# A change to a kernel

A Trainium2 kernel in Tile. Each change is traced through the code before it is run; then its result is given, and at the end why.

## The inputs

The reference program's inputs, by name, type and shape:

~~~text
x: float32 [2, 56, 56, 256]
L0_conv_wq: float32 [256, 256]
L0_conv_bq: float32 [256]
L0_conv_wk: float32 [256, 256]
L0_conv_bk: float32 [256]
L0_conv_wv: float32 [256, 256]
L0_conv_bv: float32 [256]
L0_conv_rpb: float32 [8, 13, 13]
L1_attn_wq_w: float32 [256, 256]
L1_attn_wq_b: float32 [256]
L1_attn_wk_w: float32 [256, 256]
L1_attn_wk_b: float32 [256]
L1_attn_wv_w: float32 [256, 256]
L1_attn_wv_b: float32 [256]
L1_attn_wo_w: float32 [256, 256]
L1_attn_wo_b: float32 [256]
L1_attn_wg_w: float32 [1, 1024]
L1_attn_wg_b: float32 [1]
L1_attn_kv_norm_scale: float32 [1, 8, 1, 32, 32]
L1_attn_qk_norm_scale: float32 [1, 8, 1]
L1_ffn_gate_w: float32 [256, 8]
L1_ffn_gate_b: float32 [8]
L1_ffn_W1: float32 [8, 256, 512]
L1_ffn_b1: float32 [8, 512]
L1_ffn_W2: float32 [8, 512, 256]
L1_ffn_b2: float32 [8, 256]
~~~

## The kernel

This version passes the check below. Parts that the changes do not touch are left out, as marked.

~~~python
import math
from contextlib import ExitStack
from itertools import chain
import numpy as np
import concourse.bacc as bacc
import concourse.bass as bass
import concourse.tile as tile
from concourse import mybir
from concourse._compat import with_exitstack
from concourse.bass_utils import run_bass_kernel_spmd
from concourse.masks import make_identity
F32 = mybir.dt.float32
I32 = mybir.dt.int32
# ... lines 14 to 16 left out
AX = mybir.AxisListType
PSUM = bass.MemoryType.PSUM
DRAM = bass.MemoryType.DRAM
P = 128
NB = 2
IMG = 56
L = IMG * IMG
C = 256
NG = 2
HD = 32
NH = 8
WIN = 7
QT = 8
QN = QT * QT
FT = QT + WIN - 1
KR = FT // 2
KN = KR * FT
NT = IMG // QT
VC = NH * (HD + 1)
SAFE = 60.0
TT = 112
BLK = 448
BT = BLK // NB
NST = L // BT
NTI = BLK // TT
CH = 8
NCH = TT // CH
NE, FF = 8, 512
NF = FF // P
GN_EPS = 1e-5
# ... lines 47 to 49 left out
MASKED = 1e30
LOWEST = -3e38
SL = 256
RG = NB * L + SL
NX = (2 * NB * L - NE) // SL + NE
TOK, CWC = C, C + 1
ROW = C + 16
def sure(s):
    return max(0, -((NE * (SL - 1) - 2 * BLK * (s + 1)) // SL))
def most(s):
    return 2 * BLK * (s + 1) // SL
def window_start(i):
    half = WIN // 2
    return max(i - half, 0) + (IMG - i - half - 1 if i + half >= IMG else 0)
def frame(i):
    return min(max(i * QT - WIN // 2, 0), IMG - FT)
def edge(i, n):
    return 0 if i == 0 else 2 if i == n - 1 else 1
def constants():
    c = {}
    c["gavg"] = np.kron(np.eye(P // 8), np.full((8, 8), 1 / 8)).astype(np.float32)
    ind = np.zeros((P, NG, NB, 16), np.float32)
    for g in range(NG):
        for b in range(NB):
            for p in range(P):
                ind[p, g, b, b * NH + g * 4 + p // HD] = 1
# ... lines 76 to 86 left out
    c["cand"] = np.ascontiguousarray(np.broadcast_to(cand.astype(np.float32), (P, cand.size)))
    empty = np.zeros((P, ROW), np.float32)
    empty[:, TOK] = (NB * L + np.arange(P)).astype(np.int32).view(np.float32)
    c["empty"] = empty
    tok = np.zeros((TT, NST, NTI), np.int32)
    for s in range(NST):
        for i in range(NTI):
            b, j = divmod(i, NTI // NB)
            tok[:, s, i] = b * L + s * BT + j * TT + t
    c["tok"] = tok.reshape(TT, -1)
    c["fill"] = (np.arange(2)[None, :] * P + np.arange(P)[:, None]).astype(np.float32)
    return c
def spread_rpb(rpb):
    keys = np.full((3, 3, KN, NH // 2, 2, 2, QN), -MASKED, np.float32)
    queries = np.full((3, 3, QN, NH, FT * FT), -MASKED, np.float32)
    starts = (0, 1, NT - 1)
    q = np.arange(QT)
    for er, i in enumerate(starts):
        for ec, j in enumerate(starts):
            at = np.full((NH, FT, FT, QT, QT), -MASKED, np.float32)
            for a in q:
                qr = i * QT + a
                r0 = window_start(qr)
                for b in q:
                    qc = j * QT + b
                    c0 = window_start(qc)
                    at[
                        :, r0 - frame(i) : r0 - frame(i) + WIN, c0 - frame(j) : c0 - frame(j) + WIN, a, b
                    ] = rpb[:, r0 - qr + WIN - 1 : r0 - qr + 2 * WIN - 1, c0 - qc + WIN - 1 : c0 - qc + 2 * WIN - 1]
            at = at.reshape(NH, FT * FT, QN)
            queries[er, ec] = at.transpose(2, 0, 1)
            keys[er, ec] = at.reshape(NH // 2, 2, 2, KN, QN).transpose(3, 0, 2, 1, 4)
    return keys.reshape(9, KN, -1), queries.reshape(9, QN, -1)
@with_exitstack
def hybrid_kernel(ctx: ExitStack, tc: tile.TileContext, t: dict, out: bass.AP):
# ... lines 122 to 128 stand in the diff
    ident = const.tile([P, P], F32, name="ident")
    make_identity(nc, ident)
    def load(pool, name, shape, src, eng=None, dt=F32):
        dst = pool.tile(shape, dt, name=name)
        (eng or nc.sync).dma_start(out=dst, in_=src)
# ... lines 134 to 300 stand in the diff
        const, "bo1", [TT, C], t["L1_attn_wo_b"].unsqueeze(0).to_broadcast([TT, C])
    )
    ind = load(const, "ind", [P, NG, NB, 16], t["ind"].rearrange("p (g b m) -> p g b m", g=NG, b=NB))
    rep = load(const, "rep", [16, NG, NB, P], t["rep"].rearrange("m (g b p) -> m g b p", g=NG, b=NB))
    cmask = load(const, "cmask", [TT, NCH], t["cmask"])
    lower = load(const, "lower", [TT, NE, NE], t["lower"].rearrange("p (a b) -> p a b", a=NE))
    s_sb = load(
        const,
        "s_sb",
        [P, NG, HD],
        t["L1_attn_kv_norm_scale"].rearrange("o (g h) n d e -> (o h n d) g e", g=NG),
    )
    wg_sb = const.tile([P, HD], F32, name="wg_sb")
    for h in range(4):
        nc.sync.dma_start(
            out=wg_sb[h * HD : (h + 1) * HD, :],
            in_=t["L1_attn_wg_w"].rearrange("o (d e) -> (o d) e", d=HD),
        )
    qks = const.tile([NB * NH, 1], F32, name="qks")
    for b in range(NB):
        nc.sync.dma_start(
            out=qks[b * NH : (b + 1) * NH, :],
            in_=t["L1_attn_qk_norm_scale"].rearrange("o h n -> (o h) n"),
        )
    wgb = load(const, "wgb", [NB * NH, 1], t["L1_attn_wg_b"].unsqueeze(0).to_broadcast([NB * NH, 1]))
    gw = load(const, "gw", [P, NG, NE], t["L1_ffn_gate_w"].rearrange("(k p) e -> p k e", p=P))
    gb = load(const, "gb", [TT, NE], t["L1_ffn_gate_b"].unsqueeze(0).to_broadcast([TT, NE]))
    b2 = load(const, "b2", [NE, C], t["L1_ffn_b2"])
    before = load(const, "before", [TT, TT], t["before"])
    cand = load(const, "cand", [P, 8 * NE + NX + NE], t["cand"])
    c_row, c_exp, c_num, c_num1 = (
        cand[:, i * 2 * NE : (i + 1) * 2 * NE].rearrange("p (e i) -> p e i", e=NE) for i in range(4)
    )
    c_pos, c_e = cand[:, 8 * NE : 8 * NE + NX], cand[:, 8 * NE + NX :]
    empty = load(const, "empty", [P, ROW], t["empty"])
    tok = load(const, "tok", [TT, NST * NTI], t["tok"], dt=I32)
    fill = load(const, "fill", [P, 2], t["fill"])
    every = const.tile([TT, P], F32, name="every")
    nc.gpsimd.memset(every, 1.0)
    one8 = const.tile([P, NE], F32, name="one8")
    nc.gpsimd.memset(one8, 1.0)
    l_row = const.tile([P, NX], F32, name="l_row")
    nc.vector.memset(l_row, float(NE * RG))
    l_exp = const.tile([P, NX], F32, name="l_exp")
    nc.vector.memset(l_exp, 0.0)
    for u in range(SL // P):
        nc.gpsimd.dma_start(out=xs_d[NE * RG + u * P : NE * RG + (u + 1) * P, :], in_=empty)
    sbd = const.tile([P, NG, 4, HD], F32, name="sbd")
    wbd = const.tile([P, NG, 4, HD], F32, name="wbd")
    nc.gpsimd.memset(sbd, 0.0)
    nc.gpsimd.memset(wbd, 0.0)
    for h in range(4):
        rows = slice(h * HD, (h + 1) * HD)
        nc.gpsimd.tensor_copy(sbd[rows, :, h, :], s_sb[rows])
        nc.gpsimd.tensor_tensor(
            wbd[rows, :, h, :],
            s_sb[rows],
            wg_sb[rows].unsqueeze(1).to_broadcast([HD, NG, HD]),
            ALU.mult,
# ... lines 360 to 398 stand in the diff
        xo = pool.tile([P, C], F32, tag="xo", name="xo")
        nc.vector.tensor_tensor(
            xo.rearrange("p (h d) -> p h d", h=NH),
            po[:, :, :HD],
            den.unsqueeze(2).to_broadcast([P, NH, HD]),
            ALU.mult,
# ... lines 405 to 493 stand in the diff
                    g, h = divmod(hh, 4)
                    hp = slice(h * HD, (h + 1) * HD)
                    bias = p2.tile([QN, FT * FT], F32, tag="bias", name="bias")
                    nc.sync.dma_start(
                        out=bias, in_=t["rpb_q"][kind, :, hh * FT * FT : (hh + 1) * FT * FT]
                    )
                    for b in range(NB):
                        ps = ps_s.tile([QN, FT * FT], F32, tag="ps", name="ps")
                        for k in range(2):
                            nc.tensor.matmul(
                                ps[:, k * KN : (k + 1) * KN],
                                lhsT=qb[hp, g, h % 2, b, :],
                                rhs=keys(i, j, k, b, hp, g),
                                start=True,
                                stop=True,
                            )
                        sc = p2.tile([QN, FT * FT], F32, tag="sc", name="sc")
                        nc.vector.tensor_tensor(sc, ps, bias, ALU.add)
                        high = p2.tile([QN, 1], F32, tag="high", name="high")
                        nc.vector.tensor_reduce(high, sc, AX.X, ALU.max, negate=True)
                        nc.scalar.activation(sc, sc, AF.Exp, bias=high)
                        for k in range(2):
                            pt = ps_t.tile([P, QN], F32, tag="pt", name="pt")
                            nc.tensor.transpose(
                                pt[:KN], sc[:, k * KN : (k + 1) * KN], ident[:QN, :QN]
                            )
                            pT = p2.tile([P, QN], F32, tag=f"pT{k}", name="pT")
                            nc.vector.tensor_copy(pT[:KN], pt[:KN])
                            nc.tensor.matmul(
                                po[b * QN : (b + 1) * QN, hh, :],
                                lhsT=pT[:KN],
                                rhs=vw[:KN, b, k, hh * (HD + 1) : (hh + 1) * (HD + 1)],
                                start=k == 0,
                                stop=k == 1,
                            )
                finish(p2, i, j, po, xq)
    l0.close()
    with (
        tc.tile_pool(name="l1", bufs=1) as p1,
        tc.tile_pool(name="l2", bufs=2) as p2,
        tc.tile_pool(name="l_mm", bufs=2, space=PSUM) as ps_m,
        tc.tile_pool(name="l_pu", bufs=2, space=PSUM) as ps_u,
        tc.tile_pool(name="l_acc", bufs=1, space=PSUM) as ps_a,
        tc.tile_pool(name="l_h", bufs=2, space=PSUM) as ps_h,
    ):
        NHB = NB * NH
# ... lines 540 to 552 left out
        for n in range(NG):
            qh = p1.tile([P, 4, BLK], F32, name=f"qh{n}")
            nc.gpsimd.memset(qh, 0.0)
            qhs.append(qh)
        def norm_T(x, tag, pool, xn=None):
            st = p2.tile([TT, NTI, 6], F32, tag="lst", name="lst")
            mv = p2.tile([TT, NTI, 2], F32, tag="lmv", name="lmv")
            for i in range(NTI):
                nc.vector.bn_stats(st[:, i, :], x[:, i, :])
                nc.vector.bn_aggr(mv[:, i, :], st[:, i, :])
            rs = p2.tile([TT, NTI], F32, tag="lrs", name="lrs")
            nc.vector.tensor_scalar_add(rs, mv[:, :, 1], LN_EPS)
            nc.scalar.activation(rs, rs, AF.Sqrt)
            nc.vector.reciprocal(rs, rs)
            xT = pool.tile([P, NG, BLK], F32, tag=tag, name=tag)
            if xn is None:
                xn = p1.tile([TT, NTI, C], F32, tag="xn", name="xn")
            yield
            for i in range(NTI):
                nc.vector.tensor_scalar(
                    xn[:, i, :C],
                    x[:, i, :],
                    mv[:, i, 0:1],
                    rs[:, i : i + 1],
                    ALU.subtract,
                    ALU.mult,
                )
            for g in range(NG):
                pt = ps_m.tile([P, NTI, TT], F32, tag="mm", name="pt_x")
                for i in range(NTI):
                    nc.tensor.transpose(
                        pt[:, i, :], xn[:, i, g * P : (g + 1) * P], ident[:TT, :TT]
                    )
                nc.scalar.copy(xT[:, g, :], pt.rearrange("p i t -> p (i t)"))
                yield
            return xT
        def before_pairs(s):
            nonlocal m_prev, s_prev, g_prev
            x = p2.tile([TT, NTI, C], F32, tag="x", name="x_acc")
# ... lines 592 to 598 left out
            yield
            xT = yield from norm_T(x, "xT_a", p1)
            nc.gpsimd.tensor_tensor(
                x, x, bo1.unsqueeze(1).to_broadcast([TT, NTI, C]), ALU.add
            )
            q, k, v = (
                p2.tile([P, NG, BLK], F32, tag=n, name=n) for n in ("q", "k", "v")
            )
            pd = p1.tile([P, 4, NG, BLK], F32, tag="pd", name="pd")
            for w, bias, o in ((wk1, bk1, k), (wv1, bv1, v), (wq1, bq1, q)):
                for g in range(NG):
                    ps = ps_m.tile([P, BLK], F32, tag="mm", name="p_qkv")
                    for kk in range(NG):
                        nc.tensor.matmul(
                            ps,
                            lhsT=w[:, kk, g * P : (g + 1) * P],
                            rhs=xT[:, kk, :],
# ... lines 616 to 618 left out
                    bg = bias[:, g : g + 1]
                    nc.scalar.activation(o[:, g, :], ps, AF.Identity, bias=bg)
                    if o is q:
                        nc.vector.scalar_tensor_tensor(
                            pd[:, 0, g, :], ps, bg, k[:, g, :], ALU.add, ALU.mult
                        )
                    else:
                        nc.scalar.activation(
                            pd[:, 1 if o is k else 2, g, :], ps, AF.Square, bias=bg
                        )
                    yield
            for g in range(NG):
                ps = ps_m.tile([P, BLK], F32, tag="mm", name="p_u")
                nc.tensor.matmul(
                    ps,
# ... lines 634 to 638 left out
                nc.vector.tensor_tensor(pd[:, 3, g, :], ps, k[:, g, :], ALU.mult)
                yield
            ps = ps_m.tile([P, BT], F32, tag="mm", name="p_sum")
            at = 0
            for g in range(NG):
                for b in range(NB):
                    for n in range(4):
                        nc.tensor.matmul(
                            ps[n * HD : n * HD + NHB, :],
                            lhsT=ind[:, g, b, :],
                            rhs=pd[:, n, g, b * BT : (b + 1) * BT],
                            start=at == 0,
                            stop=at == NB * NG - 1,
                        )
                    at += 1
            row = [NHB, BT]
            def part(n):
                return ps[n * HD : n * HD + NHB, :]
            sim = p1.tile(row, F32, tag="sim", name="sim")
            nc.vector.tensor_scalar_mul(sim, part(0), qks)
            rk = p1.tile(row, F32, tag="rk", name="rk")
            rv = p1.tile(row, F32, tag="rv", name="rv")
            nc.scalar.activation(rk, part(1), AF.Sqrt)
            nc.scalar.activation(rv, part(2), AF.Sqrt)
            nc.vector.tensor_scalar_max(rk, rk, NORM_MIN)
            nc.vector.scalar_tensor_tensor(rk, rv, NORM_MIN, rk, ALU.max, ALU.mult)
            nc.vector.reciprocal(rk, rk)
            gl = p2.tile(row, F32, tag="gl", name="gl")
            nc.vector.tensor_tensor(gl, part(3), rk, ALU.mult)
            yield
# ... lines 669 to 673 left out
            em = p1.tile([NHB, 2, BT], F32, tag="em", name="em")
            nc.vector.tensor_sub(em[:, 0, :], m[:, :BT], m[:, 1:])
            nc.vector.tensor_sub(em[:, 1, :], sim, m[:, 1:])
            nc.scalar.activation(em, em, AF.Exp)
            yield
            nc.vector.tensor_scalar(gl, gl, wgb, 0.0, ALU.add, ALU.max)
# ... lines 680 to 682 left out
            nc.vector.tensor_tensor_scan(
                gs, ones, gl, g_prev[:, BT - 1 : BT], ALU.mult, ALU.add
            )
            g_prev = gs
            yield
            ss = p2.tile(row, F32, tag="s", name="ss")
            nc.vector.tensor_tensor_scan(
                ss, em[:, 0, :], em[:, 1, :], s_prev[:, BT - 1 : BT], ALU.mult, ALU.add
            )
            m_prev, s_prev = m, ss
            yield
            w = p1.tile(row, F32, tag="w", name="w")
            nc.vector.tensor_scalar_add(w, ss, EPS)
            nc.vector.reciprocal(w, w)
            nc.vector.tensor_mul(w, w, em[:, 1, :])
            cf = p2.tile(row, F32, tag="cf", name="cf")
            nc.scalar.activation(cf, w, AF.Exp, scale=-1.0)
            yield
            gd = p1.tile(row, F32, tag="gd", name="gd")
            nc.vector.tensor_scalar_add(gd, gs, EPS)
            nc.vector.reciprocal(gd, gd)
            nc.vector.tensor_mul(gl, gl, rk)
            yield
            nc.vector.tensor_scalar_add(cf, cf, 1.0)
            nc.vector.reciprocal(cf, cf)
            nc.vector.tensor_mul(cf, cf, w)
            nc.vector.scalar_tensor_tensor(cf, cf, 1.0, gd, ALU.add, ALU.mult)
            yield
            ready[s] = x, q, k, v, gl, cf
        def attention(s):
            x, q, k, v, gl, cf = ready.pop(s)
            def spread(row, g):
                ps = ps_m.tile([P, BLK], F32, tag="mm", name="p_rep")
                for b in range(NB):
                    nc.tensor.matmul(
                        ps[:, b * BT : (b + 1) * BT],
# ... lines 719 to 723 left out
                return ps
            for g in range(NG):
                vg, kg, qg, qh = v[:, g, :], k[:, g, :], q[:, g, :], qhs[g]
                for h in range(4):
                    hp = slice(h * HD, (h + 1) * HD)
                    nc.scalar.copy(qh[hp, h, :], qg[hp])
                nc.vector.tensor_tensor(vg, spread(gl, g), vg, ALU.mult)
                pt = ps_m.tile([TT, NTI, P], F32, tag="mm", name="p_vt")
                for i in range(NTI):
                    nc.tensor.transpose(pt[:, i, :], vg[:, i * TT : (i + 1) * TT], ident)
                vt = p1.tile([TT, NTI, P], F32, tag="vt", name="vt")
                nc.scalar.copy(vt, pt)
                yield
                pt = ps_m.tile([TT, NTI, P], F32, tag="mm", name="p_kt")
                for i in range(NTI):
                    nc.tensor.transpose(pt[:, i, :], kg[:, i * TT : (i + 1) * TT], ident)
                km = p1.tile([TT, NTI, 4, NCH, HD], F32, tag="km", name="km")
                for c in range(NCH):
# ... lines 742 to 747 left out
                    if c % 3 == 2:
                        yield
                own = p1.tile([P, BLK], F32, tag="own", name="own")
                def pairs(n, m0, m):
                    half = n // 2
                    qc, vc, kc, oc = (
                        a.rearrange("p (c t) -> p c t", t=n) for a in (qg, vg, kg, own)
                    )
                    nc_ = BLK // n
                    shape = [P, nc_, half, half]
                    qv = p2.tile([P, BLK // n * half * half], F32, tag=f"qv{n}", name="qv")
                    qv4 = qv.rearrange("p (c t s) -> p c t s", t=half, s=half)
                    nc.gpsimd.tensor_tensor(
                        qv4,
                        qc[:, :, half:].unsqueeze(3).to_broadcast(shape),
                        vc[:, :, :half].unsqueeze(2).to_broadcast(shape),
                        ALU.mult,
                    )
                    step = max(1, nc_ * half * half // BLK)
                    cs = nc_ // step
                    for j in range(step):
                        w = cs * half * half
                        pu = ps_u.tile([P, BLK], F32, tag="pu", name="pu")
# ... lines 771 to 777 left out
                        nc.vector.tensor_tensor(
                            qv4[:, j * cs : (j + 1) * cs],
                            pu[:, :w].rearrange("p (c t s) -> p c t s", t=half, s=half),
                            kc[:, j * cs : (j + 1) * cs, :half]
                            .unsqueeze(2)
                            .to_broadcast([P, cs, half, half]),
                            ALU.mult,
                        )
                        yield
                    if half == 1:
                        add = qv.rearrange("p (c t) -> p c t", t=1)
                    else:
                        add = p1.tile([P, nc_, half], F32, tag="add", name="add")
                        nc.vector.tensor_reduce(add, qv4, AX.X, ALU.add)
                    nc.vector.tensor_add(oc[:, :, half:], oc[:, :, half:], add)
                    yield
                qv = p1.tile([P, BLK], F32, tag="qv1", name="qv")
                nc.gpsimd.tensor_tensor(qv, qg, vg, ALU.mult)
                pu = ps_u.tile([P, BLK], F32, tag="pu", name="pu")
# ... lines 797 to 803 left out
                nc.vector.tensor_tensor(own, pu, kg, ALU.mult)
                yield
                for n in (2, 4, 8):
                    yield from pairs(n, n // 2, n // 2)
                far = ps_a.tile([P, BLK], F32, tag="far", name="far")
                near = ps_a.tile([P, 4, TT], F32, tag="near", name="near")
                for i in range(NTI):
                    b = i // (NTI // NB)
                    pz = ps_m.tile([P, NCH, HD], F32, tag="mm", name="p_z")
                    for h in range(4):
                        hp = slice(h * HD, (h + 1) * HD)
# ... lines 815 to 855 left out
                    for h in range(4):
                        hp = slice(h * HD, (h + 1) * HD)
                        cols = slice(i * TT + CH, (i + 1) * TT)
# ... lines 859 to 868 left out
            for i in range(NTI):
                ps = ps_m.tile([TT, C], F32, tag="mm", name="p_out")
# ... lines 871 to 881 left out
        def route(s, x):
            nonlocal n_prev, c_prev, at_prev
            xs = p2.tile([TT, NTI, ROW], F32, tag="xs", name="xs")
            nc.gpsimd.memset(xs[:, :, CWC + NE :], 0.0)
            xT = yield from norm_T(x, "xT_f", p1, xs)
# ... lines 887 to 953 left out
            slot = p2.tile([TT, NTI, NE], F32, tag="slot", name="slot")
# ... lines 955 to 961 left out
            rows = p2.tile([TT, 2, NTI], F32, tag="rows", name="rows")
# ... lines 963 to 989 left out
            for i in range(NTI):
                ps = ps_m.tile([TT, C], F32, tag="mm", name="p_b2")
# ... lines 992 to 1001 left out
        def listed(s):
# ... lines 1003 to 1021 left out
            if hi > lo:
                at = p2.tile([P, NE], F32, tag="at", name="at")
# ... lines 1024 to 1028 left out
                some = p1.tile(small, F32, tag="some", name="some")
# ... lines 1030 to 1047 left out
                wide = [P, hi - lo, 2 * NE]
# ... lines 1049 to 1056 left out
                add = p1.tile([P, hi - lo], F32, tag="add", name="add")
# ... lines 1058 to 1097 left out
        def expert(j, xg, wj):
# ... lines 1099 to 1108 left out
            xT = p2.tile([P, NG, SL], F32, tag="xT_g", name="xT_g")
# ... lines 1110 to 1171 left out
        def together(main, *others):
            going = [[gen, n, 0] for gen, n in others]
# ... lines 1174 to 1184 left out
        for s in range(NST):
# ... lines 1186 to 1189 left out
            if tiles:
                turns = len(tiles) * (1 + NF + SL // P)
# ... lines 1192 to 1198 left out
        tiles = range(sure(NST - 2), sure(NST - 1))
        for _ in experts(tiles, numbers(tiles[0], tiles[-1] + 1)):
# ... lines 1201 to 1221 left out
        tiles = range(sure(NST - 1), NX)
        for _ in experts(tiles, numbers(tiles[0], NX)):
# ... lines 1224 to 1274 left out
~~~

## The check

Each version is built for the chip and then run in the instruction-level simulator with its race detector on. The run must end, and the outputs must be finite and agree with the reference within bounds. A version can fail by a data race, a semaphore race, a deadlock, NaN or inf, wrong values, a read of memory that it has not written, or a refusal by the build. The simulator fills memory that was never written with NaN and refuses most reads of bytes that still belong to an earlier tile. Tile gives a tile its slot at its first write; tiles of one tag take their slots in the order in which the code first writes them, while other ready work may be reordered; a deadlock over slots is found when the kernel is built.

## Change 1, to the kernel above

~~~diff
--- before.py
+++ after.py
@@ -122,7 +122,7 @@
     nc = tc.nc
     const = ctx.enter_context(tc.tile_pool(name="const", bufs=1))
     dram = ctx.enter_context(tc.tile_pool(name="dram", bufs=1, space=DRAM))
-    q_d = dram.tile([NB, C, L], F32, name="q_d")
+    q_d = [dram.tile([NB, C, BLK], F32, name=f"q_d{i}") for i in range(NT)]
     v_d = dram.tile([NB, IMG, IMG, VC], F32, name="v_d")
     x1_d = dram.tile([NB, IMG, IMG, C], F32, name="x1_d")
     xs_d = dram.tile([NE * RG + SL, ROW], F32, name="xs_d")
@@ -134,167 +134,6 @@
         return dst
     def load_wT(pool, name):
         return load(pool, name, [P, NG, C], t[name].rearrange("(k p) o -> p k o", p=P))
-    l0 = ExitStack()
-    kp = l0.enter_context(tc.tile_pool(name="l0_k", bufs=1))
-    kc = kp.tile([P, NG, NB, NT, IMG * FT], F32, name="kc")
-    top = kp.tile([P, 3, NG, NB * (L // BLK)], F32, name="top")
-    nc.vector.memset(top, 0.0)
-    with (
-        tc.tile_pool(name="gn", bufs=1) as gp,
-        tc.tile_pool(name="gn_ev", bufs=3) as ev,
-        tc.tile_pool(name="gn_ps", bufs=4, space=PSUM) as pp,
-        tc.tile_pool(name="gn_ps1", bufs=1, space=PSUM) as pp1,
-    ):
-        xT = gp.tile([P, NB, NG, L], F32, name="xT")
-        for b in range(NB):
-            for g in range(NG):
-                (nc.sync if g == 0 else nc.scalar).dma_start(
-                    out=xT[:, b, g, :], in_=t["xT"][b, g * P : (g + 1) * P, :]
-                )
-        gavg = load(gp, "gavg", [P, P], t["gavg"])
-        wq, wk, wv = (load_wT(gp, f"L0_w{n}T") for n in "qkv")
-        bq = load(gp, "bq", [P, NG], t["L0_bqP"])
-        bk = load(gp, "bk", [P, NG], t["L0_bkP"])
-        bv = load(gp, "bv", [TT, C], t["L0_conv_bv"].unsqueeze(0).to_broadcast([TT, C]))
-        values = []
-        for n in range(3):
-            o = gp.tile([TT, BLK // TT, NH, HD + 1], F32, name=f"values{n}")
-            nc.gpsimd.memset(o, 1.0)
-            values.append(o)
-        nst = L // BLK
-        st = gp.tile([P, NB * NG, nst, 6], F32, name="st")
-        mv = gp.tile([P, NB * NG, 2], F32, name="mv")
-        for b in range(NB):
-            for g in range(NG):
-                for i in range(nst):
-                    nc.vector.bn_stats(
-                        st[:, b * NG + g, i, :], xT[:, b, g, i * BLK : (i + 1) * BLK]
-                    )
-                nc.vector.bn_aggr(
-                    mv[:, b * NG + g, :],
-                    st[:, b * NG + g].rearrange("p i s -> p (i s)"),
-                )
-        nbg = NB * NG
-        chm = gp.tile([P, nbg], F32, name="chm")
-        nc.vector.tensor_copy(chm, mv[:, :, 0])
-        pm = pp1.tile([P, nbg], F32, name="pm")
-        nc.tensor.matmul(pm, lhsT=gavg, rhs=chm, start=True, stop=True)
-        gm = gp.tile([P, nbg], F32, name="gm")
-        nc.vector.tensor_copy(gm, pm)
-        dm = gp.tile([P, nbg], F32, name="dm")
-        nc.vector.tensor_sub(dm, chm, gm)
-        nc.vector.tensor_mul(dm, dm, dm)
-        nc.vector.tensor_add(dm, dm, mv[:, :, 1])
-        pv = pp1.tile([P, nbg], F32, name="pv")
-        nc.tensor.matmul(pv, lhsT=gavg, rhs=dm, start=True, stop=True)
-        gr = gp.tile([P, nbg], F32, name="gr")
-        nc.vector.tensor_scalar_add(gr, pv, GN_EPS)
-        nc.scalar.activation(gr, gr, AF.Sqrt)
-        nc.vector.reciprocal(gr, gr)
-        for b in range(NB):
-            for i in range(nst):
-                cols = slice(i * BLK, (i + 1) * BLK)
-                for g in range(NG):
-                    j = b * NG + g
-                    nc.vector.tensor_scalar(
-                        xT[:, b, g, cols],
-                        xT[:, b, g, cols],
-                        gm[:, j : j + 1],
-                        gr[:, j : j + 1],
-                        ALU.subtract,
-                        ALU.mult,
-                    )
-                for w, bias, what in ((wq, bq, "q"), (wk, bk, "k")):
-                    for g in range(NG):
-                        ps = pp.tile([P, BLK], F32, tag="pj", name=f"p{what}")
-                        for k in range(NG):
-                            nc.tensor.matmul(
-                                ps,
-                                lhsT=w[:, k, g * P : (g + 1) * P],
-                                rhs=xT[:, b, k, cols],
-                                start=k == 0,
-                                stop=k == NG - 1,
-                            )
-                        at = b * nst + i
-                        if what == "q":
-                            o = ev.tile([P, BLK], F32, tag="evq", name="evq")
-                            nc.vector.tensor_scalar(
-                                o.rearrange("p (q r c) -> p r q c", q=NT, r=QT),
-                                ps.rearrange("p (r q c) -> p r q c", q=NT, r=QT),
-                                bias[:, g : g + 1],
-                                1.0 / math.sqrt(HD),
-                                ALU.add,
-                                ALU.mult,
-                            )
-                            nc.sync.dma_start(
-                                out=q_d[b, g * P : (g + 1) * P, cols], in_=o
-                            )
-                            nc.vector.tensor_reduce(
-                                top[:, 0, g, at : at + 1], o, AX.X, ALU.max, apply_absolute_value=True
-                            )
-                            continue
-                        kv = kc[:, g, b, :, i * QT * FT : (i + 1) * QT * FT].rearrange(
-                            "p q (r c) -> p q r c", c=FT
-                        )
-                        pk = ps.rearrange("p (r c) -> p r c", c=IMG)
-                        for j in range(NT):
-                            f = frame(j)
-                            nc.scalar.activation(
-                                kv[:, j], pk[:, :, f : f + FT], AF.Identity, bias=bias[:, g : g + 1]
-                            )
-                        nc.vector.tensor_reduce(
-                            top[:, 1, g, at : at + 1], ps, AX.X, ALU.max, apply_absolute_value=True
-                        )
-                o = values[(b * nst + i) % len(values)]
-                for j in range(BLK // TT):
-                    ps = pp.tile([TT, C], F32, tag="pj", name="pvv")
-                    tok = slice(i * BLK + j * TT, i * BLK + (j + 1) * TT)
-                    for k in range(NG):
-                        nc.tensor.matmul(
-                            ps,
-                            lhsT=xT[:, b, k, tok],
-                            rhs=wv[:, k, :],
-                            start=k == 0,
-                            stop=k == NG - 1,
-                        )
-                    nc.vector.tensor_tensor(
-                        o[:, j, :, :HD],
-                        ps.rearrange("p (h d) -> p h d", h=NH),
-                        bv.rearrange("p (h d) -> p h d", h=NH),
-                        ALU.add,
-                    )
-                nc.sync.dma_start(
-                    out=v_d[b]
-                    .rearrange("r c e -> (r c) e")[cols]
-                    .rearrange("(j p) e -> p j e", p=TT),
-                    in_=o.rearrange("p j h d -> p j (h d)"),
-                )
-        nc.vector.tensor_reduce(
-            top[:NH, 2, 0, 0:1],
-            load(gp, "rp", [NH, (2 * WIN - 1) ** 2], t["L0_conv_rpb"].rearrange("h r c -> h (r c)")),
-            AX.X,
-            ALU.max,
-            apply_absolute_value=True,
-        )
-        tops = gp.tile([P, 3, NG], F32, name="tops")
-        nc.vector.tensor_reduce(tops, top, AX.X, ALU.max)
-        bka = gp.tile([P, NG], F32, name="bka")
-        nc.vector.tensor_reduce(bka, bk.unsqueeze(2), AX.X, ALU.max, apply_absolute_value=True)
-        nc.vector.tensor_add(tops[:, 1, :], tops[:, 1, :], bka)
-        nc.vector.tensor_mul(tops[:, 0, :], tops[:, 0, :], tops[:, 1, :])
-        pf = pp1.tile([1, 3, P], F32, name="pf")
-        for n, of in enumerate((tops[:, 0, 0:1], tops[:, 0, 1:2], tops[:, 2, 0:1])):
-            nc.tensor.matmul(pf[:, n, :], lhsT=of, rhs=ident, start=True, stop=True)
-        qk = gp.tile([1, NH], F32, name="qk")
-        nc.vector.tensor_reduce(
-            qk, pf[:, :NG, :].rearrange("o g (h d) -> o (g h) d", d=HD), AX.X, ALU.add
-        )
-        mx = gp.tile([1, 2], F32, name="mx")
-        nc.vector.tensor_reduce(mx[:, 0:1], qk, AX.X, ALU.max)
-        nc.vector.tensor_reduce(mx[:, 1:2], pf[:, NG, :], AX.X, ALU.max)
-        nc.vector.tensor_add(mx[:, 0:1], mx[:, 0:1], mx[:, 1:2])
-        safe = kp.tile([1, 1], I32, name="safe")
-        nc.vector.tensor_single_scalar(safe, mx[:, 0:1], SAFE, ALU.is_lt)
     wq1, wk1, wv1, wo1 = (load_wT(const, f"L1_w{n}T") for n in "qkvo")
     bq1, bk1, bv1 = (load(const, f"b{n}1", [P, NG], t[f"L1_b{n}P"]) for n in "qkv")
     bo1 = load(
@@ -360,39 +199,41 @@
         )
     ones = const.tile([NB * NH, BT], F32, name="ones")
     nc.gpsimd.memset(ones, 1.0)
-    qp = l0.enter_context(tc.tile_pool(name="l0_q", bufs=1))
+    l0 = ExitStack()
+    kp = l0.enter_context(tc.tile_pool(name="l0", bufs=1))
+    kc = kp.tile([P, NG, NB, NT, IMG * FT], F32, name="kc")
     qbs = []
     for n in range(2):
-        qb = qp.tile([P, NG, 2, NB, BLK], F32, name=f"qb{n}")
+        qb = kp.tile([P, NG, 2, NB, BLK], F32, name=f"qb{n}")
         nc.gpsimd.memset(qb, 0.0)
         qbs.append(qb)
-    def tile_rows(pool):
-        for i in range(NT):
-            qb = qbs[i % 2]
-            for g in range(NG):
-                for h in range(4):
-                    hp = slice(h * HD, (h + 1) * HD)
-                    nc.sync.dma_start(
-                        out=qb[hp, g, h % 2],
-                        in_=q_d[:, g * P + h * HD : g * P + (h + 1) * HD, i * BLK : (i + 1) * BLK].rearrange(
-                            "b p l -> p b l"
-                        ),
-                    )
-            for j in range(NT):
-                vw = pool.tile([P, NB, 2, VC], F32, tag="vw", name="vw")
-                xq = pool.tile([P, C], F32, tag="xq", name="xq")
-                for b in range(NB):
-                    for k in range(2):
-                        r = frame(i) + k * KR
-                        nc.sync.dma_start(
-                            out=vw[:KN, b, k, :],
-                            in_=v_d[b, r : r + KR, frame(j) : frame(j) + FT, :],
-                        )
-                    nc.sync.dma_start(
-                        out=xq[b * QN : (b + 1) * QN, :],
-                        in_=t["x"][b, i * QT : (i + 1) * QT, j * QT : (j + 1) * QT, :],
-                    )
-                yield i, j, qb[:, :, :, :, j * QN : (j + 1) * QN], vw, xq
+    top = kp.tile([P, 3, NG, NB * NT], F32, name="top")
+    nc.vector.memset(top, 0.0)
+    safe = kp.tile([1, 1], I32, name="safe")
+    def tile_loads(pool, i, j):
+        vw = pool.tile([P, NB, 2, VC], F32, tag="vw", name="vw")
+        xq = pool.tile([P, C], F32, tag="xq", name="xq")
+        for b in range(NB):
+            for k in range(2):
+                r = frame(i) + k * KR
+                nc.sync.dma_start(
+                    out=vw[:KN, b, k, :],
+                    in_=v_d[b, r : r + KR, frame(j) : frame(j) + FT, :],
+                )
+            nc.sync.dma_start(
+                out=xq[b * QN : (b + 1) * QN, :],
+                in_=t["x"][b, i * QT : (i + 1) * QT, j * QT : (j + 1) * QT, :],
+            )
+        return vw, xq
+    def q_loads(i):
+        qb = qbs[i % 2]
+        for g in range(NG):
+            for h in range(4):
+                hp = slice(h * HD, (h + 1) * HD)
+                nc.sync.dma_start(
+                    out=qb[hp, g, h % 2],
+                    in_=q_d[i][:, g * P + h * HD : g * P + (h + 1) * HD, :].rearrange("b p l -> p b l"),
+                )
     def finish(pool, i, j, po, xq):
         den = pool.tile([P, NH], F32, tag="den", name="den")
         nc.vector.reciprocal(den, po[:, :, HD])
@@ -405,89 +246,261 @@
         )
         nc.gpsimd.tensor_tensor(xo, xo, xq, ALU.add)
         for b in range(NB):
-            nc.sync.dma_start(
+            nc.gpsimd.dma_start(
                 out=x1_d[b, i * QT : (i + 1) * QT, j * QT : (j + 1) * QT, :],
                 in_=xo[b * QN : (b + 1) * QN, :],
             )
     def keys(i, j, k, b, rows, g):
         at = (frame(i) + k * KR) * FT
         return kc[rows, g, b, j, at : at + KN]
+    with (
+        tc.tile_pool(name="na1", bufs=1) as p1,
+        tc.tile_pool(name="na2", bufs=2) as p2,
+        tc.tile_pool(name="na3", bufs=3) as p3,
+        tc.tile_pool(name="na_pj", bufs=2, space=PSUM) as ps_p,
+        tc.tile_pool(name="na_sc", bufs=2, space=PSUM) as ps_s,
+        tc.tile_pool(name="na_po", bufs=2, space=PSUM) as ps_o,
+    ):
+        nbg = NB * NG
+        st = p1.tile([P, nbg, NT, 6], F32, name="st")
+        mv = p1.tile([P, nbg, 2], F32, name="mv")
+        def strip(i):
+            xs = p2.tile([P, NB, NG, BLK], F32, tag="xs", name="xs")
+            for b in range(NB):
+                for g in range(NG):
+                    (nc.sync if g == 0 else nc.scalar).dma_start(
+                        out=xs[:, b, g, :],
+                        in_=t["xT"][b, g * P : (g + 1) * P, i * BLK : (i + 1) * BLK],
+                    )
+            return xs
+        kept = {}
+        for i in (*range(2, NT), 0, 1):
+            xs = strip(i)
+            for b in range(NB):
+                for g in range(NG):
+                    nc.vector.bn_stats(st[:, b * NG + g, i, :], xs[:, b, g, :])
+            if i < 2:
+                kept[i] = xs
+        gavg = load(p1, "gavg", [P, P], t["gavg"])
+        wq, wk, wv = (load_wT(p1, f"L0_w{n}T") for n in "qkv")
+        bq = load(p1, "bq", [P, NG], t["L0_bqP"])
+        bk = load(p1, "bk", [P, NG], t["L0_bkP"])
+        bv = load(p1, "bv", [TT, C], t["L0_conv_bv"].unsqueeze(0).to_broadcast([TT, C]))
+        values = []
+        for n in range(2):
+            o = p1.tile([TT, 2, NH, HD + 1], F32, name=f"values{n}")
+            nc.gpsimd.memset(o, 1.0)
+            values.append(o)
+        for j in range(nbg):
+            nc.vector.bn_aggr(mv[:, j, :], st[:, j].rearrange("p i s -> p (i s)"))
+        chm = p1.tile([P, nbg], F32, name="chm")
+        nc.vector.tensor_copy(chm, mv[:, :, 0])
+        pm = ps_p.tile([P, nbg], F32, tag="pj", name="pm")
+        nc.tensor.matmul(pm, lhsT=gavg, rhs=chm, start=True, stop=True)
+        gm = p1.tile([P, nbg], F32, name="gm")
+        nc.vector.tensor_copy(gm, pm)
+        dm = p1.tile([P, nbg], F32, name="dm")
+        nc.vector.tensor_sub(dm, chm, gm)
+        nc.vector.tensor_mul(dm, dm, dm)
+        nc.vector.tensor_add(dm, dm, mv[:, :, 1])
+        pv = ps_p.tile([P, nbg], F32, tag="pj", name="pv")
+        nc.tensor.matmul(pv, lhsT=gavg, rhs=dm, start=True, stop=True)
+        gr = p1.tile([P, nbg], F32, name="gr")
+        nc.vector.tensor_scalar_add(gr, pv, GN_EPS)
+        nc.scalar.activation(gr, gr, AF.Sqrt)
+        nc.vector.reciprocal(gr, gr)
+        def project(i):
+            xs = kept.pop(i) if i in kept else strip(i)
+            for b in range(NB):
+                for g in range(NG):
+                    j = b * NG + g
+                    nc.vector.tensor_scalar(
+                        xs[:, b, g, :],
+                        xs[:, b, g, :],
+                        gm[:, j : j + 1],
+                        gr[:, j : j + 1],
+                        ALU.subtract,
+                        ALU.mult,
+                    )
+                yield
+            for b in range(NB):
+                for w, bias, what in ((wk, bk, "k"), (wq, bq, "q")):
+                    for g in range(NG):
+                        ps = ps_p.tile([P, BLK], F32, tag="pj", name=f"p{what}")
+                        for k in range(NG):
+                            nc.tensor.matmul(
+                                ps,
+                                lhsT=w[:, k, g * P : (g + 1) * P],
+                                rhs=xs[:, b, k, :],
+                                start=k == 0,
+                                stop=k == NG - 1,
+                            )
+                        at = b * NT + i
+                        if what == "q":
+                            o = p2.tile([P, BLK], F32, tag="evq", name="evq")
+                            nc.vector.tensor_scalar(
+                                o.rearrange("p (q r c) -> p r q c", q=NT, r=QT),
+                                ps.rearrange("p (r q c) -> p r q c", q=NT, r=QT),
+                                bias[:, g : g + 1],
+                                1.0 / math.sqrt(HD),
+                                ALU.add,
+                                ALU.mult,
+                            )
+                            nc.gpsimd.dma_start(out=q_d[i][b, g * P : (g + 1) * P, :], in_=o)
+                            nc.vector.tensor_reduce(
+                                top[:, 0, g, at : at + 1], o, AX.X, ALU.max, apply_absolute_value=True
+                            )
+                            yield
+                            continue
+                        kv = kc[:, g, b, :, i * QT * FT : (i + 1) * QT * FT].rearrange(
+                            "p q (r c) -> p q r c", c=FT
+                        )
+                        pk = ps.rearrange("p (r c) -> p r c", c=IMG)
+                        for j in range(NT):
+                            f = frame(j)
+                            nc.scalar.activation(
+                                kv[:, j], pk[:, :, f : f + FT], AF.Identity, bias=bias[:, g : g + 1]
+                            )
+                        nc.vector.tensor_reduce(
+                            top[:, 1, g, at : at + 1], ps, AX.X, ALU.max, apply_absolute_value=True
+                        )
+                        yield
+                for j in range(NTI):
+                    o = values[j // 2]
+                    ps = ps_p.tile([TT, C], F32, tag="pj", name="pvv")
+                    for k in range(NG):
+                        nc.tensor.matmul(
+                            ps,
+                            lhsT=xs[:, b, k, j * TT : (j + 1) * TT],
+                            rhs=wv[:, k, :],
+                            start=k == 0,
+                            stop=k == NG - 1,
+                        )
+                    nc.vector.tensor_tensor(
+                        o[:, j % 2, :, :HD],
+                        ps.rearrange("p (h d) -> p h d", h=NH),
+                        bv.rearrange("p (h d) -> p h d", h=NH),
+                        ALU.add,
+                    )
+                    if j % 2:
+                        tok = slice(i * BLK + (j - 1) * TT, i * BLK + (j + 1) * TT)
+                        nc.gpsimd.dma_start(
+                            out=v_d[b]
+                            .rearrange("r c e -> (r c) e")[tok]
+                            .rearrange("(j p) e -> p j e", p=TT),
+                            in_=o.rearrange("p j h d -> p j (h d)"),
+                        )
+                        yield
+        tables = {}
+        def scores(i, j, g, qb):
+            kind = edge(i, NT), edge(j, NT)
+            if kind not in tables:
+                bias = p1.tile([P, NG, 2, 2 * 2 * QN], F32, tag=f"bias{kind[1]}", name="bias")
+                nc.sync.dma_start(
+                    out=bias[:KN],
+                    in_=t["rpb_k"][kind[0] * 3 + kind[1]].rearrange("k (g p c) -> k g p c", g=NG, p=2),
+                )
+                tables[kind] = bias
+            sc = ps_s.tile([P, 2, NB, 2, 2, QN], F32, tag="sc", name="sc")
+            for b in range(NB):
+                for k in range(2):
+                    for p in range(2):
+                        rows = slice(p * 2 * HD, (p + 1) * 2 * HD)
+                        nc.tensor.matmul(
+                            sc[:KN, p, b, k],
+                            lhsT=keys(i, j, k, b, rows, g),
+                            rhs=qb[rows, g, :, b, j * QN : (j + 1) * QN],
+                            start=True,
+                            stop=True,
+                        )
+            wide = [KN, 2, NB, 2 * 2 * QN]
+            ex = p3.tile([P, 2, NB, 2 * 2 * QN], F32, tag="ex", name="ex")
+            nc.vector.tensor_tensor(
+                ex[:KN],
+                sc[:KN].rearrange("n p b k h q -> n p b (k h q)"),
+                tables[kind][:KN, g].unsqueeze(2).to_broadcast(wide),
+                ALU.add,
+            )
+            nc.scalar.activation(ex[:KN], ex[:KN], AF.Exp)
+            return ex.rearrange("n p b (k h q) -> n p b k h q", k=2, h=2)
+        def context(ex, g, vw, po):
+            for p in range(2):
+                for h in range(2):
+                    hh = g * 4 + p * 2 + h
+                    for k in range(2):
+                        for b in range(NB):
+                            nc.tensor.matmul(
+                                po[b * QN : (b + 1) * QN, hh, :],
+                                lhsT=ex[:KN, p, b, k, h, :],
+                                rhs=vw[:KN, b, k, hh * (HD + 1) : (hh + 1) * (HD + 1)],
+                                start=k == 0,
+                                stop=k == 1,
+                            )
+        under_way = []
+        def advance(left):
+            while len(under_way) > left:
+                i, j, g, ex, vw, xq, po = under_way.pop(0)
+                context(ex, g, vw, po)
+                if g == NG - 1:
+                    finish(p2, i, j, po, xq)
+        turns = 0
+        for i in range(2):
+            turns = sum(1 for _ in project(i))
+        for i in range(NT):
+            going, done = project(i + 2) if i + 2 < NT else iter(()), 0
+            q_loads(i)
+            for j in range(NT):
+                vw, xq = tile_loads(p3, i, j)
+                po = ps_o.tile([P, NH, HD + 1], F32, tag="po", name="po")
+                for g in range(NG):
+                    ex = scores(i, j, g, qbs[i % 2])
+                    under_way.append((i, j, g, ex, vw, xq, po))
+                    advance(2)
+                    while done * NT * NG < (j * NG + g + 1) * turns and next(going, 0) is None:
+                        done += 1
+            for _ in going:
+                pass
+        advance(0)
+        nc.vector.tensor_reduce(
+            top[:NH, 2, 0, 0:1],
+            load(p1, "rp", [NH, (2 * WIN - 1) ** 2], t["L0_conv_rpb"].rearrange("h r c -> h (r c)")),
+            AX.X,
+            ALU.max,
+            apply_absolute_value=True,
+        )
+        tops = p1.tile([P, 3, NG], F32, name="tops")
+        nc.vector.tensor_reduce(tops, top, AX.X, ALU.max)
+        bka = p1.tile([P, NG], F32, name="bka")
+        nc.vector.tensor_reduce(bka, bk.unsqueeze(2), AX.X, ALU.max, apply_absolute_value=True)
+        nc.vector.tensor_add(tops[:, 1, :], tops[:, 1, :], bka)
+        nc.vector.tensor_mul(tops[:, 0, :], tops[:, 0, :], tops[:, 1, :])
+        pf = ps_p.tile([1, 3, P], F32, tag="pj", name="pf")
+        for n, of in enumerate((tops[:, 0, 0:1], tops[:, 0, 1:2], tops[:, 2, 0:1])):
+            nc.tensor.matmul(pf[:, n, :], lhsT=of, rhs=ident, start=True, stop=True)
+        qk = p1.tile([1, NH], F32, name="qk")
+        nc.vector.tensor_reduce(
+            qk, pf[:, :NG, :].rearrange("o g (h d) -> o (g h) d", d=HD), AX.X, ALU.add
+        )
+        mx = p1.tile([1, 2], F32, name="mx")
+        nc.vector.tensor_reduce(mx[:, 0:1], qk, AX.X, ALU.max)
+        nc.vector.tensor_reduce(mx[:, 1:2], pf[:, NG, :], AX.X, ALU.max)
+        nc.vector.tensor_add(mx[:, 0:1], mx[:, 0:1], mx[:, 1:2])
+        nc.vector.tensor_single_scalar(safe, mx[:, 0:1], SAFE, ALU.is_lt)
     flag = nc.values_load(
         safe, min_val=0, max_val=1, skip_runtime_bounds_check_because="the result of a comparison"
     )
-    with tc.If(flag > 0) as fast:
-        with (
-            tc.tile_pool(name="na", bufs=2) as p2,
-            tc.tile_pool(name="na3", bufs=3) as p3,
-            tc.tile_pool(name="na_sc", bufs=3, space=PSUM) as ps_s,
-            tc.tile_pool(name="na_po", bufs=2, space=PSUM) as ps_o,
-        ):
-            tables = {}
-            def scores(i, j, g, qb):
-                kind = edge(i, NT), edge(j, NT)
-                if kind not in tables:
-                    bias = p2.tile([P, NG, 2, 2 * 2 * QN], F32, tag=f"bias{kind[1]}", name="bias")
-                    nc.sync.dma_start(
-                        out=bias[:KN], in_=t["rpb_k"][kind[0] * 3 + kind[1]].rearrange("k (g p c) -> k g p c", g=NG, p=2)
-                    )
-                    tables[kind] = bias
-                sc = ps_s.tile([P, 2, NB, 2, 2, QN], F32, tag="sc", name="sc")
-                for b in range(NB):
-                    for k in range(2):
-                        for p in range(2):
-                            rows = slice(p * 2 * HD, (p + 1) * 2 * HD)
-                            nc.tensor.matmul(
-                                sc[:KN, p, b, k],
-                                lhsT=keys(i, j, k, b, rows, g),
-                                rhs=qb[rows, g, :, b, :],
-                                start=True,
-                                stop=True,
-                            )
-                wide = [KN, 2, NB, 2 * 2 * QN]
-                ex = p3.tile([P, 2, NB, 2 * 2 * QN], F32, tag="ex", name="ex")
-                nc.vector.tensor_tensor(
-                    ex[:KN],
-                    sc[:KN].rearrange("n p b k h q -> n p b (k h q)"),
-                    tables[kind][:KN, g].unsqueeze(2).to_broadcast(wide),
-                    ALU.add,
-                )
-                nc.scalar.activation(ex[:KN], ex[:KN], AF.Exp)
-                return ex.rearrange("n p b (k h q) -> n p b k h q", k=2, h=2)
-            def context(ex, g, vw, po):
-                for p in range(2):
-                    for h in range(2):
-                        hh = g * 4 + p * 2 + h
-                        for k in range(2):
-                            for b in range(NB):
-                                nc.tensor.matmul(
-                                    po[b * QN : (b + 1) * QN, hh, :],
-                                    lhsT=ex[:KN, p, b, k, h, :],
-                                    rhs=vw[:KN, b, k, hh * (HD + 1) : (hh + 1) * (HD + 1)],
-                                    start=k == 0,
-                                    stop=k == 1,
-                                )
-            under_way = []
-            def advance(left):
-                while len(under_way) > left:
-                    i, j, g, ex, vw, xq, po = under_way.pop(0)
-                    context(ex, g, vw, po)
-                    if g == NG - 1:
-                        finish(p2, i, j, po, xq)
-            for i, j, qb, vw, xq in tile_rows(p3):
-                po = ps_o.tile([P, NH, HD + 1], F32, tag="po", name="po")
-                for g in range(NG):
-                    ex = scores(i, j, g, qb)
-                    under_way.append((i, j, g, ex, vw, xq, po))
-                    advance(2)
-            advance(0)
-    with fast.Else():
+    with tc.If(flag == 0):
         with (
             tc.tile_pool(name="ns", bufs=2) as p2,
             tc.tile_pool(name="ns_sc", bufs=2, space=PSUM) as ps_s,
             tc.tile_pool(name="ns_pt", bufs=2, space=PSUM) as ps_t,
             tc.tile_pool(name="ns_po", bufs=2, space=PSUM) as ps_o,
         ):
-            for i, j, qb, vw, xq in tile_rows(p2):
+            for i, j in ((i, j) for i in range(NT) for j in range(NT)):
+                if j == 0:
+                    q_loads(i)
+                qb = qbs[i % 2][:, :, :, :, j * QN : (j + 1) * QN]
+                vw, xq = tile_loads(p2, i, j)
                 kind = edge(i, NT) * 3 + edge(j, NT)
                 po = ps_o.tile([P, NH, HD + 1], F32, tag="po", name="po")
                 for hh in range(NH):
~~~

### Trace

1. The diff, in order.
- `q_d` becomes seven DRAM tiles `q_d0..q_d6`, each [NB, C, 448].
- The whole-image block with pools `gn`, `gn_ev`, `gn_ps`, `gn_ps1` goes. The `kc`, `top` and `safe` definitions go with it and return in a pool `l0`, beside `qbs`.
- `tile_rows` is split into `tile_loads` (tags `vw`, `xq`) and `q_loads` (buffers `qb0`, `qb1`).
- `finish` and the stores of q and v move from the sync queue to gpsimd.
- Pools `na1`, `na2`, `na3`, `na_pj`, `na_sc`, `na_po` hold strip statistics, the generator `project`, and the fast attention, which now always runs.
- The slow path runs under `tc.If(flag == 0)` and rewrites `x1_d`.

2. PSUM. `pj` holds at most [P, 448] fp32, 1792 bytes, one bank, times 2 bufs = 2. `sc` is 2·2·2·2·64 = 1024 fp32, 4096 bytes, two banks, times 2 = 4. `po` is 8·33 = 264 fp32, 1056 bytes, one bank, times 2 = 2. The sum is 8 of 8. Each `sc[:KN, p, b, k]` starts at p·512 + b·256 + k·128 and is 128 long, so it stays in one bank. `p` selects both the row half (partitions 0–63 or 64–127) and the bank. The Trainium skill's PSUM page bars different row tiles from one bank at the same time; the two halves here use different banks.

3. SBUF, small tiles rounded to 32 bytes.
- `const`: ident 512, four L1 weights 8192, three biases 96, bo1 1024, ind 256, rep 2048, cmask 64, lower 256, s_sb 256, wg_sb 128, qks and wgb 64, gw 64, gb 32, b2 1024, before 448, cand (64+56+8)·4 = 512, empty 1088, tok 224, fill 32, every 512, one8 32, l_row and l_exp 448, sbd and wbd 2048, ones 896. Sum 20256.
- `l0`: kc 2·2·7·784·4 = 87808, two qb of 14336 = 28672, top 352, safe 32. Sum 116864.
- `na1`: st 672, mv 32, gavg 512, weights 6144, bq and bk 64, bv 1024, values 4224, four statistics 128, three bias tags of 4096 = 12288, rp 704, tops, bka, qk and mx 128. Sum 25920.
- `na2`: xs 14336, evq 3584, den 64, xo 2048. Sum 20032.
- `na3`: vw 12672, xq 3072, ex 12288. Sum 28032.
The total is 211104. The skill's SBUF page gives 224 KiB less 16 KiB, about 208 KiB. It fits by about 1,700 bytes, on the printed `const` tiles; lines 122 to 128 in the diff show only the pool heads and DRAM tiles.

4. Strip slots. Do the kept strips survive the statistics loop? Order is 2,3,4,5,6,0,1 over two `xs` slots: strips 2,4,6 and 1 share one, 3,5 and 0 the other. Strips 0 and 1 remain last, one per slot, and are in `kept`. `project(0)` pops strip 0, `project(1)` pops strip 1. `strip(2)` is called at the first `next` of `project(2)`, after both have been fully traced by `sum(1 for _ in project(i))`, so its slot comes from strip 0, whose readers are all earlier. No cycle. `st` has every column i = 0..6 written before `bn_aggr`.

5. Does row i read keys or values not yet projected? `frame(0)`=0: rows 0–13, strips 0 and 1, both done. `frame(1)`=5: rows 5–18, strips 0–2; strip 2 ran during i=0. `frame(3)`=21: rows 21–34, strips 2–4; strip 4 ran during i=2. `frame(6)`=42: rows 42–55, strips 5 and 6. In general the last strip read is i+1, finished by `for _ in going: pass` in row i−1. `q_loads(i)` needs only `project(i)`. Meanwhile `project(i+2)` writes rows from 8i+16, above the 8i+10 that row i reads. All these accesses are tiles, so dependences follow trace order across queues.

6. The pacing loop. `project` yields 2 after normalising, and 2 (k) + 2 (q) + 2 (v) per batch: 14 turns. NT·NG is 14, so one turn per `scores`. An exhausted generator returns 0, and `next(going, 0) is None` stops the loop; `iter(())` for i=5,6 also returns 0. No endless Python loop.

7. Delayed consumers. `under_way` holds two entries when `scores` creates a third `ex`; `advance(2)` then consumes the oldest before a fourth is made, so 3 `ex` slots suffice. Tile t's `vw` overlaps only t−1, within 3. `po` is first written in `context`, in tile order, and `finish` of t−1 follows its g=1 context, so two bufs hold. `qb` is not used by `context`; `q_loads(i)` rewrites the buffer of row i−2, whose score matmuls are earlier in the trace. No slot cycle.

8. Bias tables with `bufs=1`. Is a replaced table read again? Tag `bias0` holds kind (0,0) for row 0, (1,0) for rows 1–5, (2,0) for row 6. Once i moves on, an old kind is never looked up, since `kind` carries `edge(i)`. Tags `bias1` and `bias2` behave likewise. Only `[:KN]` is loaded and only `[:KN]` read.

9. Written-bits in `po`. For each head the order is k=0 b=0, k=0 b=1, k=1 b=0, k=1 b=1. Batch 0 writes partitions 0–63, batch 1 writes 64–127: different quadrants, so the start of one does not clear the other's bits. The next head starts after both stop, and finished data is not cleared. In `pf`, three separate start/stop matmuls share a bank and none accumulates.

10. Values and layouts. `qb[hp, g, h % 2]` receives the same rows as before, the other half stays zero from the memset. `values[j // 2]` holds two 112-token pieces; at odd j the store covers tokens (j−1)·112 to (j+1)·112, matching `o[:, j % 2]`, with the ones column from the memset. `top` has 14 columns at b·NT+i, each written once per g by q and by k before `tops`. The key maximum omits the bias and `bka` adds it. `project` has its own local `tok`, so the constant is not clobbered.

11. Moved DMAs. Plain same-dtype fp32 copies from SBUF to DRAM are legal on the gpsimd queue by the skill's DMA page; source tiles `o`, `xo`, `values` are pool tiles, so the next writer waits for the copy's completion. The gpsimd add of `xo` and its DMA are likewise a tracked pair.

12. The branch. `safe` lives in `l0`, written before `values_load`. With `flag` 1 the fast result stays; with 0 every `x1_d` row is rewritten by the slow path in trace order. An exp overflow in the fast part would need scores beyond `SAFE`; the check's inputs are not printed. `flag == 0` as a condition is not shown elsewhere in printed lines, a small reserve.

13. Forecast. No step reached a fault. The riskiest new access is row i's read of `v_d` and `kc` beside `project(i+2)`; it is closed by `for _ in going:` and by the two strips projected ahead. The SBUF margin of about 1,700 bytes and the new condition are what remains open. A pass is expected.

Verdict before the run: it passes the check (chance of passing: 82 in 100).

### Result

The version passed the check. It also gave the right result on a Trainium2 chip.

## Why change 1 passed

A near version deadlocked:

~~~text
DeadlockException: Deadlock detected!
Tile xs_200 (needed by I-202, InstDMACopy from kernel.py::271) is waiting for a slot of tag 'xs' (without tag= or offset=, a tile's tag is its name) of pool 'na2' (bufs=2); all of that tag's slots are held by xs_182, xs_191.
Tile xq_737 (needed by I-740, InstDMACopy from kernel.py::223) is waiting for a slot of tag 'xq' (without tag= or offset=, a tile's tag is its name) of pool 'na3' (bufs=3); all of that tag's slots are held by xq_516, xq_555, xq_651.
Tile bias_1115 (needed by I-1116, InstDMACopy from kernel.py::397) is waiting for a slot of tag 'bias0' of pool 'na1' (bufs=1); all of that tag's slots are held by bias_524.
[cut]
~~~

From that version to this one:

~~~diff
--- before.py
+++ after.py
@@ -276,8 +276,10 @@
         kept = {}
         for i in (*range(2, NT), 0, 1):
-            kept[i] = strip(i)
+            xs = strip(i)
             for b in range(NB):
                 for g in range(NG):
-                    nc.vector.bn_stats(st[:, b * NG + g, i, :], kept[i][:, b, g, :])
+                    nc.vector.bn_stats(st[:, b * NG + g, i, :], xs[:, b, g, :])
+            if i < 2:
+                kept[i] = xs
         gavg = load(p1, "gavg", [P, P], t["gavg"])
         wq, wk, wv = (load_wT(p1, f"L0_w{n}T") for n in "qkv")
~~~

The place most likely to break is the `xs` tag, which has two slots (`bufs=2`) for seven first-pass strips. Statistics of all seven must exist before `gm` and `gr`, and `project` needs those. So the strips that `project` rereads must not hold both slots while a first-pass strip is still to be loaded.

The order `(*range(2, NT), 0, 1)` with `if i < 2:` and `kept[i] = xs` ensures this. Strips 2 to 6 are read only by `nc.vector.bn_stats` and their slots become free; strips 0 and 1 come last and hold one slot each. `strip(i)` reloads strips 2 to 6 later, in order.

The near version kept every strip through `kept[i] = strip(i)`, so `kept.pop(i)` in `project` reused strips 2 and 3 as well. Its message fits: `xs_200`, likely strip 4, waits while `xs_182` and `xs_191`, likely strips 2 and 3, hold both slots. Their last readers need `gm`, which needs strip 4's statistics. The `xq_737` and `bias_1115` waits are likely downstream. The rule, from the code and the message: a slot is not reusable until its tile's last traced reader.

The trace in hindsight. The trace reached the real protection in step 4, which decided the case: strips 0 and 1 remain last, one per slot. Step 5 is false in "above the 8i+10 that row i reads": at i=0 the frame starts at 0 and the last row read is 13, not 10. It stays below 16, so the conclusion holds. The recounted totals agree: 8 PSUM banks, 211104 bytes of SBUF, 14 turns.

The pass settles that the pools fit in SBUF and that the build accepts `flag == 0`. Step 12 rested on unprinted inputs; for scores beyond `SAFE`, the overflow doubt was not run as far as the result shows. The chip run gave the right result too.

To carry over. When a first pass over rotating tiles feeds a statistic that a second pass needs, count which tiles the second pass rereads. While the first pass still has a tile to load, the tiles already kept must leave it a slot of the tag.
